# A change to a kernel

A Trainium2 kernel in raw Bass. Each change is traced through the code before it is run; then its result is given, and at the end why.

## The inputs

The reference program's inputs, by name, type and shape:

~~~text
x: float32 [6250, 512]
src: int32 [106250]
dst: int32 [106250]
L0_gnn_Wq: float32 [512, 512]
L0_gnn_bq: float32 [512]
L0_gnn_Wv: float32 [512, 512]
L0_gnn_bv: float32 [512]
L0_gnn_Wg: float32 [512, 512]
L0_gnn_bg: float32 [512]
L0_gnn_gamma: float32 [512]
L0_gnn_beta: float32 [512]
~~~

## The kernel

This version passes the check below. Parts that the changes do not touch are left out, as marked.

~~~python
from contextlib import ExitStack
import numpy as np
import concourse.bass as bass
from concourse import mybir
F32 = mybir.dt.float32
F32R = mybir.dt.float32r
F16 = mybir.dt.float16
BF16 = mybir.dt.bfloat16
I32 = mybir.dt.int32
U32 = mybir.dt.uint32
U16 = mybir.dt.uint16
ALU = mybir.AluOpType
ACT = mybir.ActivationFunctionType
AX = mybir.AxisListType
P = 128
LEAD = 18
BIG = 4096.0
UP = 1024.0
PAIR = 520
PI = float(np.pi)
TURN_HI = 6.28125
TURN_MID = float(np.float32(2 * np.pi - 6.28125))
TURN_LO = float(2 * np.pi - 6.28125 - TURN_MID)
ROUND = 12582912.0
HALF_PI = float(np.float32(np.pi / 2))
def done(n):
    return n + (1 + LEAD)
def freed(n, depth):
    return n + (1 + LEAD - depth)
def build_layer(nc, x, x_turned, src_by_chunk, dst_by_chunk, dst_flat, edges, Wq, bq, Wv, bv, Wg, bg, gamma, beta, out):
    N, D = x.shape
    E = edges
    B = D // P
    TILES = -(-N // P)
    FULL = N // P
    TAIL = N - FULL * P
    CHUNKS = -(-E // P)
    GROUPS = -(-CHUNKS // P)
    GROUP = 9
    HIST_TILES = -(-CHUNKS // (3 * GROUP))
    SCALED = HIST_TILES + 3
# ... lines 42 to 52 stand in the diff
    NORM_EPS = 1e-10
    QV_RING = 3
    STEPS = TILES * PER_TILE
    HEAD, DRAIN = 18, 24
    def qv_at(t):
        return 16 * (min(t, V_FIRST) - QV_RING) // 3 + 3 * max(0, t - V_FIRST)
# ... lines 59 to 64 left out
    SIN_AT = COS_END + 6
    def sin_at(t):
        return SIN_AT + 3 * t
    SIN_END = sin_at(TILES - 1) + 3
    OUT_AT = SIN_END + 6
    def out_at(n):
# ... lines 71 to 77 stand in the diff
    own_values = nc.dram_tensor("own_rows_plus_values", [TILES * P, D], F32).ap()
    ctx = ExitStack()
    with ctx:
        def sb(name, shape, dt):
            return ctx.enter_context(nc.sbuf_tensor(name, shape, dt))
        def sem(name):
            return ctx.enter_context(nc.semaphore(name))
        def bank(name):
# ... lines 86 to 92 stand in the diff
        with nc.sbuf_tensor("operands_raw", [P, 8, D], F32) as operands_raw:
            pass
        operands = sb("operands", [P, 8, D], F32R)
        stage = sb("stage", [P, 6, D], F32)
        combine = sb("combine", [P, D], F32)
        bias = sb("bias", [P, 2, D], F32)
        extra_row = sb("extra_row", [P, PAIR], F32)
        extra_hot = sb("extra_hot", [P, P], BF16)
        extra_index = sb("extra_index", [P, 1], U32)
# ... lines 102 to 108 stand in the diff
        squares_out = sb("squares_out", [P, D], BF16)[:, :]
        row_square = sb("row_square", [P, TILES], F32)
# ... lines 111 to 117 stand in the diff
        cos_sin_v = sb("cos_sin_v", [P, 2 * TILES], F32)
        dinv = sb("dinv", [P, TILES], F32)
        cos_sin = sb("cos_sin", [P, 2 * TILES], F32)
        row_sum = sb("row_sum", [P, TILES], F32)
        schedule = sb("schedule", [1, 3 * TILES], I32)
        stats = sb("stats", [P, 6, 8], F32)
# ... lines 124 to 142 left out
        bias_raw = nodes[:, 12 * D:13 * D]
        neg = nodes[:, 40 * D:40 * D + COLS]
        degrees = nodes[:, 42 * D:42 * D + P]
        late = 44 * D
# ... lines 147 to 156 left out
        twice_room = pairs[:, :, :].rearrange("p a d -> p (a d)")
        dst_mod2, dst_div2 = (twice_room[:, n * COLS:(n + 1) * COLS].bitcast(BF16).rearrange("p (c two) -> p c two", two=2)
                              for n in range(2))
        hot_room = stage[:, 2:6, :].rearrange("p a d -> p (a d)")
        mod_hot = [hot_room[:, h * GROUP * 64:(h + 1) * GROUP * 64].bitcast(BF16).rearrange("p (c j) -> p c j", j=P)
                   for h in range(2)]
        DIVW = TILES + 1
        div_base = 2 * GROUP * 64
        div_hot = [hot_room[:, div_base + h * GROUP * DIVW // 2:div_base + (h + 1) * GROUP * DIVW // 2]
                   .bitcast(BF16).rearrange("p (c j) -> p c j", j=DIVW) for h in range(2)]
        iota_bf = sb("iota_bf", [P, P], BF16)
        zero_bf = sb("zero_bf", [P, P], BF16)
# ... lines 169 to 175 stand in the diff
            return row[:, D:D + 1]
        def pairs_until(t):
            return 0 if t < SCALED else min(t - 3, 10 * (t - SCALED + 1) // 3) if t < TILES else TILES
        def split_until(t):
            return max(0, pairs_until(t) - 1) if t < TILES else TILES
        FACTOR_GROUPS = [(0, HIST_TILES, SCALED - 1), (HIST_TILES, 40, SCALED + 7), (40, 45, SCALED + 11), (45, TILES, TILES)]
        def factors_for(n):
            return 1 + sum(n >= b for a, b, t in FACTOR_GROUPS)
        def plain(ap):
            return ap.bitcast(F32)
        def tile_of(ap, t, w=D):
            return ap[:, t * w:(t + 1) * w] if isinstance(t, int) else ap[:, bass.ds(t * w, w)]
        def dram_rows(ap, t, r):
            return ap[t * P:t * P + r, :] if isinstance(t, int) else ap[bass.ds(t * P, r), :]
# ... lines 190 to 193 left out
        def column(ap, c):
            return ap[:, c:c + 1] if isinstance(c, int) else ap[:, bass.ds(c, 1)]
        s = {}
        for name in (
            "setup_done", "dst_loaded", "src_loaded", "nat_loaded", "bias_loaded", "src_kept",
            "pair_hi", "pair_split", "pair_scaled", "factors_ready", "own_scaled", "squared", "dst_placed", "own_summed", "x_hi", "x_split", "combined_stored",
            "combine_loaded", "m_split", "v_kept", "q_biased", "rows_bias_loaded",
            "moment_split", "o_turned", "consts_set", "bias_summed", "degrees_flat", "degrees_turned", "chunk_indexed", "extra_indexed", "extra_staged",
            "chunk_summed", "extra_landed", "extra_summed", "raw_rounded",
            "g_summed", "g_x_hi", "g_kept", "degrees_kept", "root_taken",
            "gcn_combined", "q_summed", "q_rect", "q_stats", "q_root", "q_scaled",
            "q_kept", "q_hi", "q_paired", "v_squared", "angle_ready", "cos_sin_ready", "m_summed", "m_hi", "moment_ready",
# ... lines 206 to 208 left out
            "ranges_turned", "schedule_ready", "dst_staged", "bins_used", "bins_ready", "g_x_split",
            "degrees_summed", "dinv_ready", "chunk_hot",
# ... lines 211 to 216 left out
        landed = [sem(f"row_landed{n}") for n in range(RING)]
        g_x_loaded = [sem(f"g_x_loaded{n}") for n in range(4)]
        x_loaded = [sem(f"x_loaded{n}") for n in range(XT_RING)]
        own_stored = [sem(f"own_stored{n}") for n in range(3)]
        v_stored = [sem(f"v_stored{n}") for n in range(3)]
        pair_stored = [sem(f"pair_stored{n}") for n in range(PAIRS)]
# ... lines 223 to 227 left out
        def wait_apart(eng, semaphore, value):
            value = eng.to_reg(value) if not isinstance(value, int) else value
            eng.wait_ge(s["setup_done"], 1)
            eng.wait_ge(semaphore, value)
        def surplus_of(eng, seq):
            return eng.value_load(column(schedule, seq + 2 * TILES), min_val=0, max_val=CHUNKS - 1)
        def surplus_range(eng, seq):
            return (eng.value_load(column(schedule, seq), min_val=0, max_val=CHUNKS - 1),
                    eng.value_load(column(schedule, seq + TILES), min_val=PER_TILE, max_val=CHUNKS - 1 + PER_TILE))
        def chunk_number(seq, k):
            return seq * PER_TILE + k
        def q_tile(t):
# ... lines 240 to 249 stand in the diff
            return operands_f16[:, g % 4, 0:D], operands_f16[:, g % 4, D:2 * D]
        def m_values(g):
            return plain(operands[:, 4 + g % 4, :])
        def q_room(t):
            return stage[:, t % 2, :]
        def v_room(t):
            return stage[:, 3 + v_nth(t) % QV_RING, :]
# ... lines 257 to 263 stand in the diff
                    yield t, q - begin(t)
        @block.sync
        def _(sp):
            def g_load(t):
                if t - XT_RING >= V_FIRST:
                    sp.wait_ge(s["v_summed"], done(v_nth(t - XT_RING)))
# ... lines 270 to 282 left out
            row = lambda v: v.rearrange("(a n) -> a n", a=1).to_broadcast([P, D])
            sp.dma_start(bias[:, 0, :], row(bq)).then_inc(s["bias_loaded"], 16)
            sp.dma_start(bias[:, 1, :], row(bv)).then_inc(s["bias_loaded"], 16)
            sp.dma_start(bias_raw, row(bg)).then_inc(s["bias_loaded"], 16)
            def table_store(t):
                sp.wait_ge(s["pair_scaled"], t + 1)
                sp.wait_ge(s["pair_split"], t + 1)
                sp.dma_start(dram_rows(table, t, P), pairs[:, t % PAIRS, :]).then_inc(pair_stored[t % PAIRS], 16)
            def x_load(t):
                if t < XT_RING:
                    sp.wait_ge(s["v_summed"], done(v_nth(TILES - XT_RING + t)))
# ... lines 294 to 296 left out
            for t in range(0, TILES):
# ... lines 298 to 301 left out
                elif t + XT_RING - TILES < QV_RING:
# ... lines 303 to 305 left out
            for n in range(PAIRS):
                sp.wait_ge(pair_stored[n], 16 * len(range(n, TILES, PAIRS)))
            def combine_load(seq):
                nth = v_nth(seq)
                sp.wait_ge(own_stored[nth % QV_RING], 16 * (nth // QV_RING + 1))
# ... lines 311 to 315 left out
            def combined_load(n):
                sp.wait_ge(o_stored[n % 4], n // 4 * 16)
                sp.wait_ge(s["combined_stored"], n * 16 + 16)
                sp.dma_start(stage[:, 2 + n % 4, :], dram_rows(combined, n, P)).then_inc(oc_loaded[n % 4], 16)
            def out_x_load(n, r):
                sp.wait_ge(s["o_stats2"], freed(n, 2))
                sp.dma_start(stage[0:r, n % 2, :], dram_rows(x, n, r)).then_inc(ox_loaded[n % 2], 16)
            for q in range(-HEAD, STEPS):
                seq, k = q // PER_TILE, q % PER_TILE
                if q >= 0 and k == 10:
                    combine_load(seq)
                for t, at in in_flight(qv_at, TILES, q):
                    if at == 0 and t + QV_RING < TILES:
                        x_load(t + QV_RING)
                if q == ANGLES:
                    for nth in (TILES - 3, TILES - 2, TILES - 1):
                        sp.wait_ge(v_stored[nth % QV_RING], 16 * (nth // QV_RING + 1))
                    sp.wait_ge(s["v_kept"], done(TILES - 1))
                    sp.wait_ge(s["q_biased"], done(TILES - 1))
                    sp.dma_start(bias[:, 1, :], row(bg)).then_inc(s["rows_bias_loaded"], 16)
                    sp.dma_start(bias[:, 0, :], row(gamma)).then_inc(s["rows_bias_loaded"], 16)
# ... lines 337 to 344 left out
                if q == OUT_AT:
                    sp.wait_ge(s["moment_split"], 8)
                    sp.dma_start(bias[:, 1, :], row(beta)).then_inc(s["rows_bias_loaded"], 16)
# ... lines 348 to 355 left out
        def _(pool):
# ... lines 357 to 360 left out
            pool.iota(node_id[:, :], pattern=[[1, P]], base=0, channel_multiplier=0,
                      allow_small_or_imprecise_dtypes=True)
            pool.iota(iota_bf[:, :], pattern=[[1, P]], base=0, channel_multiplier=0,
                      allow_small_or_imprecise_dtypes=True)
            pool.iota(chunk_id, pattern=[[P, GROUPS]], base=0, channel_multiplier=1,
                      allow_small_or_imprecise_dtypes=True)
# ... lines 367 to 373 stand in the diff
            pool.tensor_copy(src_cols[:, :], src_i).then_inc(s["src_kept"], 1)
            def pair_scale(n):
                pool.wait_ge(s["factors_ready"], factors_for(n))
                pool.wait_ge(pair_stored[n % PAIRS], n // PAIRS * 16)
                pool.tensor_copy(scale_of(pairs[:, n % PAIRS, :]), column(row_scale, n)).then_inc(s["pair_scaled"], 1)
            for n in range(TILES):
                pair_scale(n)
            pool.wait_ge(s["setup_done"], 1)
            for n in range(PAIRS):
# ... lines 383 to 413 stand in the diff
                        had = pool.snap(extras_done)
                        wait_apart(pool, s["extra_summed"], had + LEAD)
                        pool.tensor_copy(extra_dst[:, :], column(dst_cols, c)).then_inc(s["extra_staged"], 1)
                        wait_apart(pool, s["extra_staged"], had + (1 + LEAD))
                        pool.tensor_scalar(extra_dst[:, :], extra_dst[:, :], float(seq * P), None, ALU.subtract)
                        pool.tensor_copy(extra_index[:, :], column(src_cols, c))\
                            .then_inc(s["extra_indexed"], 1)
                        wait_apart(pool, s["extra_indexed"], had + (1 + LEAD))
                        pool.indirect_dma_start(
                            out=extra_row[:, :], out_offset=None, in_=table,
# ... lines 424 to 436 stand in the diff
                act.wait_ge(s[name], 16)
                act.copy(hi, raws[n]).then_inc(s["raw_rounded"], 1)
            act.dma_start(raws[0], Wg.rearrange("(k p) n -> p k n", p=P)).then_inc(s["g_raw_loaded"], 16)
            round_weight(0, "g_raw_loaded", g_hi)
            def g_round(t):
                act.wait_ge(g_x_loaded[t % XT_RING], t // XT_RING * 16 + 16)
                act.copy(operands[:, t % XT_RING, :], operands_raw[:, 4 + t % XT_RING, :]).then_inc(s["g_x_hi"], 1)
            def x_round(t):
                act.wait_ge(x_loaded[t % XT_RING], t // XT_RING * 16 + 16)
                act.copy(operands[:, qv_slot(t), :], operands_raw[:, 4 + qv_slot(t), :]).then_inc(s["x_hi"], 1)
            def g_keep(t, n):
                act.wait_ge(s["g_summed"], done(t))
                act.copy(tile_of(nodes, t), banks[3 + n][:, :]).then_inc(s["g_kept"], 1)
            def square(n):
                act.wait_ge(s["g_kept"], done(n))
                act.wait_ge(s["squared"], n)
                act.activation(squares_out, tile_of(nodes, n), ACT.Square, accum_out=column(row_square, n))\
                    .then_inc(s["squared"], 1)
            def pair_hi(n):
                act.wait_ge(s["factors_ready"], factors_for(n))
                act.wait_ge(pair_stored[n % PAIRS], n // PAIRS * 16)
                act.activation(halves(pairs[:, n % PAIRS, :])[0], tile_of(nodes, n), ACT.Copy,
                               scale=column(row_factor, n)).then_inc(s["pair_hi"], 1)
            def v_store(t):
                act.wait_ge(s["v_kept"], done(v_nth(t)))
                act.dma_start(dram_rows(values, t, P), v_room(t)).then_inc(v_stored[v_nth(t) % QV_RING], 16)
            def own_store(t):
                act.wait_ge(s["own_summed"], done(v_nth(t)))
                act.dma_start(dram_rows(own_values, t, P), own_room(t)).then_inc(own_stored[v_nth(t) % QV_RING], 16)
            def v_square(t):
                act.wait_ge(s["v_kept"], done(v_nth(t)))
                if v_nth(t) > 0:
                    act.wait_ge(s["v_squared"], done(v_nth(t) - 1))
                squares = one_hot[:, 0:4, :].rearrange("p a n -> p (a n)") if t >= V_FIRST else squares_out
                act.activation(squares, v_room(t), ACT.Square, accum_out=column(row_v_square, t))\
                    .then_inc(s["v_squared"], 1)
            def q_rectify(t):
                q = q_tile(t)
                act.wait_ge(s["q_biased"], done(t))
                act.activation(q, q, ACT.Relu).then_inc(s["q_rect"], 1)
            def q_root(t):
                st = stats[:, t % 3, :]
                act.wait_ge(s["q_stats"], done(t))
                act.activation(st[:, 2:3], st[:, 1:2], ACT.Sqrt, bias=ln_eps).then_inc(s["q_root"], 1)
            def q_normalise(t):
                q, st = q_tile(t), stats[:, t % 3, :]
                act.wait_ge(s["q_scaled"], done(t))
                act.wait_ge(s["q_paired"], freed(t, 2))
                if t == 0:
                    for n in range(QV_RING):
                        act.wait_ge(own_stored[n], 16 * len(range(n, EARLY_V, QV_RING)))
                act.activation(q_room(t), q, ACT.Relu, scale=st[:, 3:4], bias=st[:, 4:5],
                               accum_out=column(row_sum, t)).then_inc(s["q_kept"], 1)
            def q_first_half(t):
                act.wait_ge(s["q_kept"], done(t))
                act.activation(halves(q_tile(t))[0], q_room(t), ACT.Copy, scale=UP).then_inc(s["q_hi"], 1)
            g_round(0)
            g_round(1)
            for t in range(0, TILES):
# ... lines 496 to 508 left out
                if t == 20:
                    act.wait_ge(s["src_kept"], 1)
# ... lines 511 to 522 left out
                if t > V_FIRST:
                    v_store(t - 1)
                    own_store(t - 1)
                    v_square(t - 1)
                for n in range(min(begun + 2, until), until):
                    pair_hi(n)
            square(FULL)
            for n in range(pairs_until(TILES - 1), TILES):
                pair_hi(n)
# ... lines 532 to 537 stand in the diff
            def m_round(g):
                v_hi, _ = m_parts(g)
                act.wait_ge(s["m_summed"], freed(g, 4))
                act.wait_ge(mv_loaded[g % 4], g // 4 * 16 + 16)
                act.activation(v_hi, m_values(g), ACT.Copy, scale=column(cos_sin_v, g % TILES * 2 + g // TILES))\
                    .then_inc(s["m_hi"], 1)
            def moments_hi(sweep):
                for b in range(B):
                    act.wait_ge(s["moment_ready"], 4 * sweep + b + 1)
                    act.activation(weights[:, 2 * sweep, b, :], stage[:, 2 + b, :], ACT.Copy, scale=moment_down)\
                        .then_inc(s["moment_hi"], 1)
            def o_round(n, slot):
                act.wait_ge(s["o_turned"], done(n))
                act.wait_ge(s["o_products"], freed(n, 2))
                act.copy(operands[:, 2 * slot, :], turned_banks[slot][:, :]).then_inc(s["o_hi"], 1)
            def o_root(n, j, which):
                st = stats[:, j, :]
                act.wait_ge(s[f"o_stats{which}"], done(n))
                act.activation(operands[:, 5 + n % 2, :], stage[:, 2 + j, :], ACT.Square, bias=st[:, 1:2],
                               accum_out=st[:, 2:3]).then_inc(s[f"o_squared{which}"], 1)
                act.wait_ge(s[f"o_squared{which}"], n + 1)
                act.activation(st[:, 2:3], st[:, 2:3], ACT.Sqrt, bias=ln_eps, scale=1.0 / D)\
                    .then_inc(s[f"o_root{which}"], 1)
            def o_last(n, j, r):
                z = stage[0:r, 2 + j, :]
                act.wait_ge(s["o_final"], done(n))
                act.activation(z, z, ACT.Identity, scale=stats[0:r, j, 3:4], bias=stats[0:r, j, 4:5])\
                    .then_inc(s["o_scaled2"], 1)
                act.wait_ge(s["o_scaled2"], done(n))
                act.dma_start(dram_rows(out, n, r), z).then_inc(o_stored[j], 16)
            for q in range(-HEAD, STEPS + DRAIN):
# ... lines 569 to 574 stand in the diff
                    if at == 5 and t < V_FIRST:
                        v_store(t)
# ... lines 577 to 589 stand in the diff
                    act.activation(cos_sin[:, :], cos_sin[:, :], ACT.Sin).then_inc(s["cos_sin_ready"], 1)
                    act.wait_ge(s["cos_sin_ready"], 1)
                    act.activation(cs[:, :, 0:2], cos_sin[:, :].rearrange("p (t c) -> p t c", c=2), ACT.Copy, scale=UP)\
                        .then_inc(s["cs_rounded"], 1)
                    act.wait_ge(s["cs_split"], 1)
                    m_round(0)
# ... lines 596 to 617 left out
        def _(dve):
# ... lines 619 to 629 left out
            for name in ("g_x_split", "bins_ready", "own_summed", "gcn_combined", "x_split", "q_paired",
                         "v_kept", "q_biased", "q_stats", "q_scaled", "m_split", "o_split", "o_norm_ready",
                         "o_stats1", "o_stats2", "o_final", "chunk_hot"):
                dve.sem_inc(s[name], LEAD)
# ... lines 634 to 641 left out
            dve.tensor_copy(dst_cols[:, :], dst_i)
# ... lines 643 to 649 left out
            dve.tensor_tensor(g_lo, raws[0], plain(g_hi), ALU.subtract).then_inc(s["raw_split"], 1)
# ... lines 651 to 654 left out
            def factors(a, b):
# ... lines 656 to 664 left out
            def pair_split(n):
                pair = pairs[:, n % PAIRS, :]
                hi, lo = halves(pair)
                dve.wait_ge(s["pair_hi"], n + 1)
                dve.scalar_tensor_tensor(lo, tile_of(nodes, n), column(row_factor, n), hi, ALU.mult, ALU.subtract)\
                    .then_inc(s["pair_split"], 1)
            def between_tiles(t):
# ... lines 672 to 677 left out
                if t == 1:
                    dve.wait_ge(s["bias_loaded"], 48)
                    dve.tensor_tensor(bias[:, 1, :], bias[:, 1, :], bias_raw, ALU.add).then_inc(s["bias_summed"], 1)
                if 3 <= t < 3 + 4 * B and t % 2:
                    n, b = 1 + (t - 3) // (2 * B), (t - 3) // 2 % B
                    dve.wait_ge(s["raw_rounded"], n + 1)
                    dve.tensor_tensor(weights[:, 2 * n - 1, b, :], raws[n][:, b, :], plain(weights[:, 2 * n - 2, b, :]),
# ... lines 685 to 696 left out
                if t == SCALED - 2:
                    dve.memset(pairs[:, :, D:PAIR], 0.0)
                for group in FACTOR_GROUPS:
                    if group[2] == t:
                        factors(*group[0:2])
# ... lines 702 to 714 left out
                if t == 33:
                    link(dve.tensor_reduce(lim_lo, grid, AX.X, ALU.min))
                    link(dve.tensor_scalar(limit, first_node[:, :], float(P), None, ALU.add))
# ... lines 718 to 728 left out
                if t == 40:
                    link(dve.tensor_scalar(col[0:TILES, 0:1], col[0:TILES, 0:1], BIG, float(CHUNKS - 1), ALU.add, ALU.min))
                    link(dve.tensor_scalar(col[0:TILES, 2:3], col[0:TILES, 0:1], float(PER_TILE), None, ALU.add))
# ... lines 732 to 734 left out
                if t == 44:
                    dve.wait_ge(s["ranges_turned"], 1)
                    dve.tensor_copy(schedule[:, :], banks[7][0:1, 0:3 * TILES]).then_inc(s["schedule_ready"], 1)
                if t == 45:
                    dve.wait_ge(s["schedule_ready"], 1)
                    dve.sem_inc(s["setup_done"], 1)
            def bins(b):
                c0, half = b * GROUP, b % 2
                dve.wait_ge(s["bins_used"], freed(b, 2))
                for hot, twice, count, width in ((div_hot[half], dst_div2, GROUP, DIVW), (mod_hot[half], dst_mod2, GROUP, P)):
# ... lines 745 to 750 left out
            def g_split(t):
                rest, raw = operands[:, 4 + t % XT_RING, :], operands_raw[:, 4 + t % XT_RING, :]
                dve.wait_ge(s["g_x_hi"], done(t))
                dve.tensor_tensor(rest, raw, plain(operands[:, t % XT_RING, :]), ALU.subtract)\
                    .then_inc(s["g_x_split"], 1)
            def x_split(t):
                rest, raw = operands[:, 4 + qv_slot(t), :], operands_raw[:, 4 + qv_slot(t), :]
                dve.wait_ge(s["x_hi"], done(t))
                dve.tensor_tensor(rest, raw, plain(operands[:, qv_slot(t), :]), ALU.subtract)\
                    .then_inc(s["x_split"], 1)
            def v_keep(t):
                nth = v_nth(t)
                dve.wait_ge(v_stored[nth % QV_RING], nth // QV_RING * 16)
                dve.wait_ge(s["v_squared"], freed(nth, QV_RING))
# ... lines 765 to 773 stand in the diff
                dve.wait_ge(own_stored[nth % QV_RING], nth // QV_RING * 16)
                dve.wait_ge(s["g_kept"], done(t))
                dve.wait_ge(s["v_kept"], done(nth))
                dve.scalar_tensor_tensor(own_room(t), q_tile(t), column(own_scale, t), v_room(t), ALU.mult, ALU.add)\
# ... lines 778 to 784 stand in the diff
                link = linked("variance_linked", t, 1)
                dve.wait_ge(s["q_rect"], done(t))
                link(dve.bn_stats(bn_parts[:, j, :], q_tile(t)))
                dve.bn_aggr(stats[:, j, 0:2], bn_parts[:, j, :]).then_inc(s["q_stats"], 1)
            def q_factors(t):
                st = stats[:, t % 3, :]
                link = linked("factors_linked", t, 1)
                dve.wait_ge(s["q_root"], done(t))
# ... lines 793 to 795 left out
            def q_pair(t):
                hi, lo = halves(q_tile(t))
                dve.wait_ge(s["q_hi"], done(t))
                dve.scalar_tensor_tensor(lo, q_room(t), UP, hi, ALU.mult, ALU.subtract).then_inc(s["q_paired"], 1)
            g_split(0)
            g_split(1)
            for t in range(0, TILES):
                if t > V_FIRST:
# ... lines 804 to 812 left out
                if t > V_FIRST:
# ... lines 814 to 817 left out
                    pair_split(n)
            for group in FACTOR_GROUPS:
                if group[2] == TILES:
                    factors(*group[0:2])
            v_keep(FULL)
            own_sum(FULL)
# ... lines 824 to 836 stand in the diff
                        dve.wait_ge(s["v_squared"], done(EARLY_V - 1))
# ... lines 838 to 844 stand in the diff
                    .then_inc(s["chunk_hot"], 1)
            def extra_chunks(seq, surplus):
                with dve.If(surplus > 0):
                    with dve.Fori(0, surplus):
                        had = dve.snap(extras_done)
                        dve.wait_ge(s["extra_summed"], had + LEAD)
# ... lines 851 to 854 left out
            def combine_tile(seq):
                dve.wait_ge(s["combine_loaded"], seq * 16 + 16)
                dve.wait_ge(s["gcn_summed"], done(seq))
                dve.scalar_tensor_tensor(combine[:, :], gcn_banks[seq % 2][:, :], column(dinv, seq), combine[:, :],
                                         ALU.mult, ALU.add).then_inc(s["gcn_combined"], 1)
            h = stage[:, 2, 0:TILES]
            turns = stage[:, 2, 64:64 + TILES]
            pair = cos_sin[:, :].rearrange("p (t c) -> p t c", c=2)
            def spread_extremes():
                dve.wait_ge(s["q_kept"], done(TILES - 1))
                dve.wait_ge(s["v_squared"], done(TILES - 1))
# ... lines 866 to 884 left out
            def reduce_angles():
# ... lines 886 to 895 left out
                link(dve.tensor_copy(pair[:, :, 1], h))
                link(dve.scalar_tensor_tensor(turns, h, -1.0, h, ALU.mult, ALU.max))
                dve.tensor_scalar(pair[:, :, 0], turns, -1.0, HALF_PI, ALU.mult, ALU.add).then_inc(s["angle_ready"], 1)
            def split_angles():
                dve.wait_ge(s["cs_rounded"], 1)
                dve.tensor_scalar(cos_sin_v[:, :], cos_sin[:, :], v_factor, None, ALU.mult)
                dve.scalar_tensor_tensor(cs[:, :, 2:4], pair, UP, cs[:, :, 0:2], ALU.mult, ALU.subtract)\
                    .then_inc(s["cs_split"], 1)
            def m_split(g):
                v_hi, v_lo = m_parts(g)
                dve.wait_ge(s["m_hi"], done(g))
                dve.scalar_tensor_tensor(v_lo, m_values(g), column(cos_sin_v, g % TILES * 2 + g // TILES), v_hi,
                                         ALU.mult, ALU.subtract).then_inc(s["m_split"], 1)
            def moments(sweep):
                dve.wait_ge(s["m_summed"], done(sweep * TILES + FULL))
                dve.wait_ge(s["rows_bias_loaded"], 32)
                if sweep == 0:
# ... lines 913 to 919 left out
                    link(dve.tensor_tensor(sums[:, :, 2:4], split_sums, plain(sums[:, :, 0:2]), ALU.subtract))
# ... lines 921 to 923 left out
                for b in range(B):
                    at = 2 * b + sweep
                    dve.scalar_tensor_tensor(stage[:, 2 + b, :], bias[:, 1, :], moment_sums[:, at:at + 1],
                                             banks[3 + b][:, :], ALU.mult, ALU.add).then_inc(s["moment_ready"], 1)
                for b in range(B):
                    dve.wait_ge(s["moment_hi"], 4 * sweep + b + 1)
                    dve.scalar_tensor_tensor(weights[:, 2 * sweep + 1, b, :], stage[:, 2 + b, :], moment_down,
                                             plain(weights[:, 2 * sweep, b, :]), ALU.mult, ALU.subtract)\
                        .then_inc(s["moment_split"], 1)
            def o_split(n, slot):
                dve.wait_ge(s["o_hi"], done(n))
                dve.tensor_tensor(operands[:, 2 * slot + 1, :], turned_banks[slot][:, :],
                                  plain(operands[:, 2 * slot, :]), ALU.subtract).then_inc(s["o_split"], 1)
            def o_norm(n, slot):
                st = stats[:, 4 + slot, :]
                pair = cos_sin[:, 2 * n:2 * n + 2]
                link = linked("norm_linked", n, 2)
                dve.wait_ge(s["o_normed"], done(n))
                link(dve.tensor_tensor_reduce(st[:, 0:4].rearrange("p (l c) -> p l c", c=2),
                                              turned_banks[slot][:, 0:4].rearrange("p (l c) -> p l c", c=2),
                                              pair.unsqueeze(1).to_broadcast([P, 2, 2]), 1.0, NORM_EPS,
                                              ALU.mult, ALU.add, st[:, 6:7]))
                link(dve.reciprocal(st[:, 7:8], st[:, 6:7]))
                dve.tensor_scalar(st[:, 4:6], pair, st[:, 7:8], None, ALU.mult).then_inc(s["o_norm_ready"], 1)
            def less_mean(link, j, total):
                link(total)
                return dve.tensor_scalar(stats[:, j, 1:2], stats[:, j, 0:1], -1.0 / D, None, ALU.mult)
            def o_mix(n, j):
                z, slot = stage[:, 2 + j, :], n % 2
# ... lines 953 to 960 left out
                link(dve.scalar_tensor_tensor(z, banks[3 + 2 * slot][:, :], stats[:, 4 + slot, 4:5],
                                              z if n < FULL else combine[:, 0:D], ALU.mult, ALU.add))
# ... lines 963 to 965 left out
            def o_affine(n, j):
                z, st = stage[:, 2 + j, :], stats[:, j, :]
# ... lines 968 to 970 left out
                link(dve.scalar_tensor_tensor(z, z, st[:, 1:2], bias[:, 0, :], ALU.add, ALU.mult))
                link(dve.scalar_tensor_tensor(z, z, st[:, 3:4], bias[:, 1, :], ALU.mult, ALU.add))
                dve.wait_ge(ox_loaded[n % 2], n // 2 * 16 + 16)
                total = dve.scalar_tensor_tensor(z, z, 0.0, stage[:, n % 2, :], ALU.max, ALU.add,
# ... lines 975 to 983 left out
            for q in range(-HEAD, STEPS + DRAIN):
                seq, k = q // PER_TILE, q % PER_TILE
                if 0 <= q < STEPS:
                    if k == AHEAD:
                        surplus = surplus_of(dve, seq)
                    chunk(seq, k)
                    if k == PER_TILE - 1:
                        extra_chunks(seq, surplus)
                    if k == 4 and seq > 0:
                        combine_tile(seq - 1)
                if q == STEPS:
                    combine_tile(FULL)
                for t, at in in_flight(qv_at, TILES, q):
                    if at == 2 and t + 1 < TILES:
                        x_split(t + 1)
                    if at == 4 and t < V_FIRST:
# ... lines 1000 to 1012 stand in the diff
                if q == ANGLES + 1:
                    scale_angles()
                if q == ANGLES + 2:
                    reduce_angles()
                if q == ANGLES + 5:
# ... lines 1018 to 1046 left out
        def _(pe):
            for name in ("g_summed", "bins_used", "chunk_summed", "gcn_summed",
                         "v_summed", "q_summed", "m_summed", "o_turned", "o_normed", "o_products"):
                pe.sem_inc(s[name], LEAD)
            pe.sem_inc(s["extra_summed"], LEAD)
            extras_done = pe.alloc_register("pe_extras")
            pe.reg_mov(extras_done, 0)
            def products(out_ap, pairs, start, stop):
                for n, ((a_hi, a_lo), (b_hi, b_lo)) in enumerate(pairs):
                    pe.matmul(out_ap, a_hi, b_hi, start=start and n == 0, stop=False, skip_group_check=True)
                    pe.matmul(out_ap, a_hi, b_lo, start=False, stop=False, skip_group_check=True)
                    last = pe.matmul(out_ap, a_lo, b_hi, start=False, stop=stop and n == len(pairs) - 1,
# ... lines 1059 to 1079 left out
            def bins(b):
                half = b % 2
                pe.wait_ge(s["bins_ready"], done(b))
                for c in range(GROUP):
                    last = pe.matmul(banks[5][:, 0:TILES], mod_hot[half][:, c, :], div_hot[half][:, c, 0:TILES],
                                     start=False, stop=False, skip_group_check=True)
                last.then_inc(s["bins_used"], 1)
            def g_product(t, n, blocks):
                pairs = [((operands[:, t % XT_RING, b * P:(b + 1) * P], operands[:, 4 + t % XT_RING, b * P:(b + 1) * P]),
                          (g_hi[:, b, :], g_lo[:, b, :])) for b in blocks]
                return products(banks[3 + n][:, :], pairs, blocks[0] == 0, blocks[-1] == B - 1)
            def x_product(bank_, slot, blocks, which):
                pairs = [((operands[:, slot, b * P:(b + 1) * P], operands[:, 4 + slot, b * P:(b + 1) * P]),
                          (weights[:, which, b, :], weights[:, which + 1, b, :])) for b in blocks]
                return products(bank_[:, :], pairs, blocks[0] == 0, blocks[-1] == B - 1)
            def g_tile(t, n):
                pe.wait_ge(s["g_x_split"], done(t))
                pe.wait_ge(s["g_kept"], freed(t, 2))
# ... lines 1098 to 1108 left out
                if t >= V_FIRST:
                    if t == V_FIRST:
                        pe.wait_ge(s["raw_split"], 1 + 2 * B)
                    pe.wait_ge(s["v_kept"], freed(v_nth(t), 2))
                    x_product(v_bank(t), t % XT_RING, range(B), 2).then_inc(s["v_summed"], 1)
            pe.wait_ge(s["raw_split"], 1)
            pe.matmul(banks[5][:, 0:P], zero_bf[:, :], zero_bf[:, :], start=True, stop=False,
                      skip_group_check=True)
# ... lines 1117 to 1123 stand in the diff
                        pe.wait_ge(s["v_kept"], done(EARLY_V - 1))
                pe.wait_ge(s["chunk_hot"], done(chunk_number(seq, k)))
                pe.matmul(gcn_banks[seq % 2][:, :], one_hot[:, k % HOT, :], hi, start=k == 0, stop=False,
                          skip_group_check=True)
                pe.matmul(gcn_banks[seq % 2][:, :], one_hot[:, k % HOT, :], lo, start=False, stop=False,
                          skip_group_check=True).then_inc(s["chunk_summed"], 1)
            def end_tile(seq, surplus):
                with pe.If(surplus > 0):
                    with pe.Fori(0, surplus):
                        had = pe.snap(extras_done)
                        pe.wait_ge(s["extra_ready"], had + 1)
                        hi, lo = halves(extra_row)
                        pe.matmul(gcn_banks[seq % 2][:, :], extra_hot[:, :], hi, start=False, stop=False,
                                  skip_group_check=True)
                        pe.matmul(gcn_banks[seq % 2][:, :], extra_hot[:, :], lo, start=False, stop=False,
# ... lines 1139 to 1142 left out
            def qv_step(t, at):
                j, slot = t % QV_RING, qv_slot(t)
                if at == 0:
                    pe.wait_ge(s["x_split"], done(t))
                    if t == 1:
                        pe.wait_ge(s["g_kept"], done(FULL))
                    if t == 2:
                        pe.wait_ge(s["setup_done"], 1)
                    if t >= QV_RING:
                        pe.wait_ge(s["q_biased"], freed(t, QV_RING))
                        if t < V_FIRST:
                            pe.wait_ge(s["v_kept"], freed(v_nth(t), QV_RING))
                    if t == 0:
                        pe.wait_ge(s["raw_split"], 1 + 2 * B)
                if t >= V_FIRST:
# ... lines 1158 to 1182 left out
            def m_products(g, blocks):
                t, sweep = g % TILES, g // TILES
                r = rows_of(t)
                f_hi, f_lo = halves(q_tile(t))
# ... lines 1187 to 1220 left out
            def o_turn(n, slot):
                pe.wait_ge(s["o_split"], freed(n, 2))
                pe.wait_ge(s["o_norm_ready"], freed(n, 2))
                for b in range(B):
                    block, cols = turned_banks[slot][:, b * P:(b + 1) * P], slice(b * P, (b + 1) * P)
                    hi, lo = halves(q_tile(n))
                    pe.matmul(block, hi[:, cols], ident_h[:, :], start=True, stop=False)
                    last = pe.matmul(block, lo[:, cols], ident_h[:, :], start=False, stop=True)
                last.then_inc(s["o_turned"], 1)
            def o_pairs(slot, blocks):
                hi, lo = operands[:, 2 * slot, :], operands[:, 2 * slot + 1, :]
                return [(hi[:, b * P:(b + 1) * P], lo[:, b * P:(b + 1) * P]) for b in blocks]
            def o_norms(n, slot, b):
                both = turned_banks[slot]
                (hi, lo), = o_pairs(slot, [b])
                pe.matmul(both[:, 0:4], hi, sums[:, b, :], start=b == 0, stop=False, skip_group_check=True)
                return pe.matmul(both[:, 0:2], lo, sums[:, b, 0:2], start=False, stop=b == B - 1,
                                 skip_group_check=True)
            def o_product(which, slot, blocks):
                pairs = [(f, (weights[:, 2 * which, b, :], weights[:, 2 * which + 1, b, :]))
                         for b, f in zip(blocks, o_pairs(slot, blocks))]
                return products(banks[3 + 2 * slot + which][:, :], pairs, blocks[0] == 0, blocks[-1] == B - 1)
# ... lines 1243 to 1263 left out
            for q in range(-HEAD, STEPS + DRAIN):
                seq, k = q // PER_TILE, q % PER_TILE
# ... lines 1266 to 1285 left out
                if 0 <= q < STEPS:
                    if k == AHEAD:
                        surplus = surplus_of(pe, seq)
                    chunk(seq, k)
                    if k == PER_TILE - 1:
                        end_tile(seq, surplus)
# ... lines 1292 to 1321 left out
~~~

## The check

Each version is built for the chip and then run in the instruction-level simulator with its race detector on. The run must end, and the outputs must be finite and agree with the reference within bounds. A version can fail by a data race, a semaphore race, a deadlock, NaN or inf, wrong values, a read of memory that it has not written, or a refusal by the build. The simulator fills memory that was never written with NaN and refuses most reads of bytes that still belong to an earlier tile.

## Change 1, to the kernel above

~~~diff
--- before.py
+++ after.py
@@ -42,11 +42,12 @@
     V_FIRST = HIST_TILES + 1
     EARLY_V = TILES - V_FIRST
     PER_TILE = 18
-    RING = 9
+    RING = 13
+    LAID = 4
     HOT = 6
     PAIRS = 4
     AHEAD = 12
-    LAY_OUT = 11
+    LAY_OUT = 1
     COLS = GROUPS * P
     XT_RING = 4
     LN_EPS = 1e-5
@@ -71,7 +72,7 @@
         return OUT_AT + 7 * n
     assert B == 4 and TAIL and FULL == 48 and out_at(FULL) + 7 < STEPS and qv_at(0) >= -HEAD
     assert 3 * GROUP * HIST_TILES <= COLS and CHUNKS + PER_TILE <= COLS
-    assert PER_TILE % RING == 0 and PER_TILE % HOT == 0
+    assert RING == 9 + PAIRS and RING <= LEAD and PER_TILE % HOT == 0
     table = nc.dram_tensor("scaled_g", [TILES * P, PAIR], F32).ap()
     values = nc.dram_tensor("values", [TILES * P, D], F32).ap()
     combined = nc.dram_tensor("gcn_plus_values", [TILES * P, D], F32).ap()
@@ -86,7 +87,7 @@
             return ctx.enter_context(nc.psum_tensor(name, [P, D], F32))
         nodes = sb("nodes", [P, TILES * D], F32)
         weights = sb("weights", [P, 4, B, D], F32R)
-        gathered = sb("gathered", [P, RING * PAIR], F32R)
+        gathered = sb("gathered", [P, 9 * PAIR], F32R)
         pairs = sb("pairs", [P, PAIRS, PAIR], F32)
         with nc.sbuf_tensor("operands_f16", [P, 8, 2 * D], F16) as operands_f16:
             pass
@@ -102,7 +103,7 @@
         extra_dst = sb("extra_dst", [P, 1], F32)
         src_cols = sb("src_cols", [P, COLS], U16)
         dst_cols = sb("dst_cols", [P, COLS], F32)
-        index_slots = sb("index_slots", [P, 2 * PER_TILE], U32)
+        index_slots = sb("index_slots", [P, LAID * PER_TILE], U32)
         one_hot = sb("one_hot", [P, HOT, P], BF16)
         ident = sb("ident", [P, P], F32)
         node_id = sb("node_id", [P, P], F32)
@@ -111,7 +112,7 @@
         row_scale = sb("row_scale", [P, TILES], F32)
         row_factor = sb("row_factor", [P, TILES], F32)
         own_scale = sb("own_scale", [P, TILES], F32)
-        dst_slots = sb("dst_slots", [P, 2 * PER_TILE], F32)
+        dst_slots = sb("dst_slots", [P, LAID * PER_TILE], F32)
         dst_in_tile = sb("dst_in_tile", [P, 2 * PER_TILE], F32)
         ident_h = sb("ident_h", [P, P], F16)
         row_v_square = sb("row_v_square", [P, TILES], F32)
@@ -169,7 +170,8 @@
         raws = [nodes[:, (32 + n * B) * D:(32 + (n + 1) * B) * D].rearrange("p (k n) -> p k n", n=D)
                 for n in range(3)]
         g_hi, g_lo = (gathered[:, n * B * D:(n + 1) * B * D].rearrange("p (b d) -> p b d", d=D) for n in range(2))
-        row_ring = [gathered[:, n * PAIR:(n + 1) * PAIR] for n in range(RING)]
+        row_ring = [gathered[:, n * PAIR:(n + 1) * PAIR].bitcast(F32) for n in range(RING - PAIRS)]
+        row_ring += [pairs[:, n, :] for n in range(PAIRS)]
         def halves(row):
             return row[:, 0:D // 2].bitcast(F16), row[:, D // 2:D].bitcast(F16)
         def scale_of(row):
@@ -240,10 +242,13 @@
             return tile_of(nodes, t)
         def out_late(n, at):
             return at if n < FULL else at + max(0, STEPS - 7 - out_at(FULL))
-        LAST_TILES = {TILES - 2: {7: 3, 9: 4, 10: 5, 12: 6, 13: 7, 15: 9, 16: 10, 17: 11},
-                      TILES - 1: {7: 2, 9: 3, 10: 4, 12: 5, 13: 6, 15: 7, 16: 8, 17: 9}}
-        def q_late(t, at):
-            return at if t < V_FIRST else LAST_TILES[t][at] if t in LAST_TILES else at - 3
+        Q_EVENTS = ("bias", "rectify", "variance", "root", "factors", "normalise", "half", "pair")
+        WITH_V = dict(zip(Q_EVENTS, (10, 12, 13, 15, 16, 18, 19, 20)))
+        WITHOUT_V = dict(zip(Q_EVENTS, (5, 7, 8, 10, 11, 13, 14, 15)))
+        LAST_TILES = {TILES - 2: dict(zip(Q_EVENTS, (3, 4, 5, 7, 8, 10, 11, 12))),
+                      TILES - 1: dict(zip(Q_EVENTS, (2, 3, 4, 5, 6, 7, 8, 9)))}
+        def q_event(t, name):
+            return LAST_TILES.get(t, WITHOUT_V if t >= V_FIRST else WITH_V)[name]
         def v_nth(t):
             return t - V_FIRST if t >= V_FIRST else t + EARLY_V
         def m_parts(g):
@@ -257,7 +262,7 @@
         def v_bank(t):
             return gcn_banks[t % 2] if t >= V_FIRST else banks[2 + t % QV_RING]
         def own_room(t):
-            return stage[:, v_nth(t) % QV_RING, :] if t >= V_FIRST else pairs[:, v_nth(t) % QV_RING, 0:D]
+            return stage[:, v_nth(t) % QV_RING, :] if t >= V_FIRST else q_tile(t)
         def in_flight(begin, tiles, q):
             for t in range(tiles):
                 if 0 <= q - begin(t) <= DRAIN:
@@ -367,7 +372,6 @@
             pool.iota(first_node[:, :], pattern=[[P, TILES]], base=0, channel_multiplier=0,
                       allow_small_or_imprecise_dtypes=True)
             pool.memset(zero_bf[:, :], 0.0).then_inc(s["consts_set"], 1)
-            pool.sem_inc(s["chunk_indexed"], LEAD)
             pool.sem_inc(s["extra_indexed"], LEAD)
             pool.sem_inc(s["extra_staged"], LEAD)
             pool.wait_ge(s["src_loaded"], 16)
@@ -383,31 +387,17 @@
                 pool.wait_ge(pair_stored[n], 16 * len(range(n, TILES, PAIRS)))
             extras_done = pool.alloc_register("pool_extras")
             pool.reg_mov(extras_done, 0)
-            def lay_out(seq):
-                first = pool.value_load(column(schedule, seq), min_val=0, max_val=CHUNKS - 1)
-                surplus = surplus_of(pool, seq)
-                at = seq % 2 * PER_TILE
-                if seq >= 2:
-                    pool.wait_ge(s["chunk_hot"], done(chunk_number(seq - 2, PER_TILE - 1)))
-                    pool.wait_ge(s["dst_placed"], seq - 1)
-                pool.tensor_copy(dst_slots[:, at:at + PER_TILE], dst_cols[:, bass.ds(first, PER_TILE)])\
-                    .then_inc(s["dst_staged"], 1)
-                pool.tensor_copy(index_slots[:, at:at + PER_TILE], src_cols[:, bass.ds(first, PER_TILE)])\
-                    .then_inc(s["chunk_indexed"], 1)
-                return surplus
-            def gather_tile(seq, surplus):
-                at = seq % 2 * PER_TILE
+            def gather_tile(seq):
+                at = seq % LAID * PER_TILE
                 pool.wait_ge(s["chunk_indexed"], done(seq))
-                following = None
                 for k in range(PER_TILE):
-                    if k == LAY_OUT and seq + 1 < TILES:
-                        following = lay_out(seq + 1)
                     if chunk_number(seq, k) >= RING:
                         pool.wait_ge(s["chunk_summed"], freed(chunk_number(seq, k), RING))
                     pool.indirect_dma_start(
-                        out=plain(row_ring[k % RING]), out_offset=None, in_=table,
+                        out=row_ring[chunk_number(seq, k) % RING], out_offset=None, in_=table,
                         in_offset=bass.IndirectOffsetOnAxis(ap=index_slots[:, at + k:at + k + 1], axis=0)
-                    ).then_inc(landed[k % RING], 16)
+                    ).then_inc(landed[chunk_number(seq, k) % RING], 16)
+                surplus = surplus_of(pool, seq)
                 with pool.If(surplus > 0):
                     first, end = surplus_range(pool, seq)
                     with pool.Fori(first + PER_TILE, end) as c:
@@ -424,13 +414,11 @@
                             in_offset=bass.IndirectOffsetOnAxis(ap=extra_index[:, :], axis=0)
                         ).then_inc(s["extra_landed"], 16)
                         pool.reg_add(extras_done, extras_done, 1)
-                return following
-            surplus = lay_out(0)
             for seq in range(0, TILES):
-                surplus = gather_tile(seq, surplus)
+                gather_tile(seq)
         @block.scalar
         def _(act):
-            for name in ("g_x_hi", "g_kept", "q_rect", "q_root", "x_hi", "q_hi", "v_squared",
+            for name in ("chunk_indexed", "g_x_hi", "g_kept", "q_rect", "q_root", "x_hi", "q_hi", "v_squared",
                          "q_kept", "m_hi", "o_hi", "o_root1", "o_root2", "o_scaled2"):
                 act.sem_inc(s[name], LEAD)
             def round_weight(n, name, hi):
@@ -532,6 +520,20 @@
             v_store(FULL)
             own_store(FULL)
             v_square(FULL)
+            def lay_out(seq):
+                first = act.value_load(column(schedule, seq), min_val=0, max_val=CHUNKS - 1)
+                at = seq % LAID * PER_TILE
+                if seq >= LAID:
+                    act.wait_ge(s["chunk_hot"], done(chunk_number(seq - LAID, PER_TILE - 1)))
+                    act.wait_ge(s["dst_placed"], seq - LAID + 1)
+                act.copy(dst_slots[:, at:at + PER_TILE], dst_cols[:, bass.ds(first, PER_TILE)])\
+                    .then_inc(s["dst_staged"], 1)
+                act.copy(index_slots[:, at:at + PER_TILE], src_cols[:, bass.ds(first, PER_TILE)])\
+                    .then_inc(s["chunk_indexed"], 1)
+            act.wait_ge(s["setup_done"], 1)
+            act.wait_ge(s["src_kept"], 1)
+            for seq in range(LAID - 1):
+                lay_out(seq)
             def store_combined(seq):
                 act.wait_ge(s["gcn_combined"], done(seq))
                 act.dma_start(dram_rows(combined, seq, P), combine[:, 0:D]).then_inc(s["combined_stored"], 16)
@@ -569,6 +571,8 @@
                 seq, k = q // PER_TILE, q % PER_TILE
                 if 0 < q < STEPS and seq > 0 and k == 6:
                     store_combined(seq - 1)
+                if 0 < q < STEPS and k == LAY_OUT and seq + LAID - 2 < TILES:
+                    lay_out(seq + LAID - 2)
                 for t, at in in_flight(qv_at, TILES, q):
                     if at == 1 and t + 1 < TILES:
                         x_round(t + 1)
@@ -577,13 +581,13 @@
                         v_square(t)
                     if at == 6 and t < V_FIRST:
                         own_store(t)
-                    if at == q_late(t, 9):
+                    if at == q_event(t, "rectify"):
                         q_rectify(t)
-                    if at == q_late(t, 12):
+                    if at == q_event(t, "root"):
                         q_root(t)
-                    if at == q_late(t, 15):
+                    if at == q_event(t, "normalise"):
                         q_normalise(t)
-                    if at == q_late(t, 16):
+                    if at == q_event(t, "half"):
                         q_first_half(t)
                 if q == ANGLES + 2:
                     act.wait_ge(s["angle_ready"], 1)
@@ -765,9 +769,6 @@
                 dve.wait_ge(s["v_summed"], done(nth))
                 dve.tensor_tensor(v_room(t), v_bank(t)[:, :], bias[:, 1, :], ALU.add).then_inc(s["v_kept"], 1)
             def own_sum(t):
-                if t == 0:
-                    for n in range(PAIRS):
-                        dve.wait_ge(pair_stored[n], 16 * len(range(n, TILES, PAIRS)))
                 if t == V_FIRST:
                     dve.wait_ge(s["own_scaled"], 1)
                 nth = v_nth(t)
@@ -778,7 +779,8 @@
                     .then_inc(s["own_summed"], 1)
             def q_bias(t):
                 dve.wait_ge(s["q_summed"], done(t))
-                dve.wait_ge(s["own_summed"], done(v_nth(t)))
+                nth = v_nth(t)
+                dve.wait_ge(own_stored[nth % QV_RING], 16 * (nth // QV_RING + 1))
                 dve.tensor_tensor(q_tile(t), banks[5 + t % QV_RING][:, :], bias[:, 0, :], ALU.add).then_inc(s["q_biased"], 1)
             def q_variance(t):
                 j = t % 3
@@ -824,13 +826,13 @@
             for n in range(split_until(TILES - 1), TILES):
                 pair_split(n)
             def place_in_tile(seq):
-                at = seq % 2 * PER_TILE
+                at, laid = seq % 2 * PER_TILE, seq % LAID * PER_TILE
                 dve.wait_ge(s["dst_staged"], seq + 1)
-                dve.tensor_scalar(dst_in_tile[:, at:at + PER_TILE], dst_slots[:, at:at + PER_TILE], float(seq * P), None,
+                dve.tensor_scalar(dst_in_tile[:, at:at + PER_TILE], dst_slots[:, laid:laid + PER_TILE], float(seq * P), None,
                                   ALU.subtract).then_inc(s["dst_placed"], 1)
             def chunk(seq, k):
                 n = chunk_number(seq, k)
-                row = plain(row_ring[k % RING])
+                row = row_ring[n % RING]
                 if k == 0:
                     if seq == 0:
                         place_in_tile(0)
@@ -838,7 +840,7 @@
                     dve.wait_ge(s["dst_placed"], seq + 1)
                 if k == PER_TILE - 1 and seq + 1 < TILES:
                     place_in_tile(seq + 1)
-                dve.wait_ge(landed[k % RING], seq * (16 * PER_TILE // RING) + 16 * (k // RING + 1))
+                dve.wait_ge(landed[n % RING], 16 * (n // RING + 1))
                 dve.wait_ge(s["chunk_summed"], freed(n, HOT))
                 dve.tensor_scalar(one_hot[:, k % HOT, :], iota_bf[:, :],
                                   column(dst_in_tile, seq % 2 * PER_TILE + k), scale_of(row), ALU.is_equal, ALU.mult)\
@@ -1000,13 +1002,13 @@
                         v_keep(t)
                     if at == 5 and t < V_FIRST:
                         own_sum(t)
-                    if at == q_late(t, 7):
+                    if at == q_event(t, "bias"):
                         q_bias(t)
-                    if at == q_late(t, 10):
+                    if at == q_event(t, "variance"):
                         q_variance(t)
-                    if at == q_late(t, 13):
+                    if at == q_event(t, "factors"):
                         q_factors(t)
-                    if at == q_late(t, 17):
+                    if at == q_event(t, "pair"):
                         q_pair(t)
                 if q == ANGLES:
                     spread_extremes()
@@ -1117,7 +1119,7 @@
             for t in range(0, TILES):
                 g_tile(t, t % 2)
             def chunk(seq, k):
-                hi, lo = halves(row_ring[k % RING])
+                hi, lo = halves(row_ring[chunk_number(seq, k) % RING])
                 if k == 0:
                     pe.wait_ge(s["gcn_combined"], freed(seq, 2))
                     if seq == 0:
~~~

### Trace

1. The diff, in order.
- RING 9→13, LAID=4, LAY_OUT 11→1, and the RING assert changes.
- `gathered` stays at 9 rows. `row_ring` gains the four `pairs` rows.
- `index_slots` and `dst_slots` grow to LAID*18 columns.
- `q_late` is replaced by `q_event` tables, moving eight q events on DVE and ACT.
- `own_room` for early tiles moves from `pairs` to `q_tile(t)` in `nodes`.
- Pool loses `lay_out` and the LEAD on `chunk_indexed`; gathers use n % 13.
- ACT gains `lay_out` (three before the loop, one per tile at k==1) and the LEAD.
- `own_sum` loses its `pair_stored` waits. `q_bias` waits `own_stored` instead of `own_summed`.
- `place_in_tile`, both `chunk` functions and the `landed` waits are re-indexed.

2. Ring of 13. Gather n waits `chunk_summed` at freed(n,13) = n+6. The semaphore starts at 18, so chunks 0..n-13 are summed. For n=13 the wait is 19: chunk 0 is done. DVE waits `landed[n % RING]` at 16*(n//13+1): chunk 0 needs 16, chunk 13 needs 32, and chunk 881 (slot 10, n//13=67) needs 1088. One gather is in flight per slot, as the Trainium skill's DMA page demands for a shared semaphore. The count closes.

3. Do rows 9..12 collide with table stores from `pairs`? Pool runs `pool.wait_ge(pair_stored[n], 16 * len(range(n, TILES, PAIRS)))` for all four before any gather. Those stores followed `pair_scaled` and `pair_split`, and early own sums no longer live there. This is closed by that loop.

4. Own sums in place. `own_sum(t)` reads and writes q_tile(t) at at=5, and ACT stores it at at=6. `q_bias(t)` at at=10 waits `own_stored[nth % QV_RING]` at 16*(nth//3+1), the count of that very store. The overwrite comes after the DMA has read the tile. Dropping `own_summed` loses nothing, since the store itself waited for it.

5. `lay_out` on ACT. The prologue lays 0, 1, 2. At q=1 (seq=0, k=1) the loop calls lay_out(0+4-2) = lay_out(2) a second time; lay_out(3) comes at q=19. So `chunk_indexed` runs one high: done(3)=22 is met by the repeated tile 2. Can the gather of tile 3 read unwritten slots? Chunk 54 also waits for chunk 41 on PE. PE reaches q=41 only after x tiles whose `x_round` ACT issues after q=19, for example x_round(8) at q=22, used by PE at qv_at(8)=26. In-order ACT completion thus orders the slot write. The repeat of tile 2 is likewise ahead of x_round(4) at q=1, and chunk 36 needs chunk 23. The excess count is a weakness, but for these tiles a chain through other semaphores covers it.

6. Reuse of slots: lay_out(s) waits `chunk_hot` for the last chunk of s-4 and `dst_placed` at s-3, so both readers are finished. `src_cols` is covered by `src_kept`, and the schedule and `dst_cols` by `setup_done`. The U16→U32 copy on ACT passes through fp32, exact for values of 16 bits; the Trainium skill does not say whether this dtype pair is refused.

7. The event tables, steady part. Early tiles sit 16/3 apart: bias at 10, and PE reuses a q bank three tiles later, 16 steps on. Late tiles sit 3 apart: bias at 5, reuse at 9. For `normalise(t)`, the wait is `act.wait_ge(s["q_paired"], freed(t, 2))`, which is t+17, while pair(m) brings the semaphore to m+19; so pair(t-2) must be done. With WITHOUT_V, normalise(t) falls at 13. Tile t-2 started 6 steps earlier, so its half lies at 14-6=8 and its pair at 15-6=9, both before 13. The steady part closes.

8. The last tiles. Let b = qv_at(46); V_FIRST is HIST_TILES+1, and `(HIST_TILES, 40, ...)` keeps it below 46, so tiles 47 and 48 begin at b+3 and b+6.
- Tile 46, WITHOUT_V: normalise b+13, half b+14, pair b+15.
- Tile 47: normalise b+3+10 = b+13, half b+14, pair b+15.
- Tile 48: normalise b+6+7 = b+13, half b+14, pair b+15.

At q=b+13 ACT runs, in t order, q_normalise(46), (47) and (48). Normalise(47) needs pair(45), whose half is at b-3+14 = b+11 and pair at b+12: fine. Normalise(48) needs `q_paired` ≥ 48+17 = 65, which is pair(46).

9. Can pair(46) happen? `q_pair(46)` has `dve.wait_ge(s["q_hi"], done(46))`, incremented only by `q_first_half(46)` on ACT. That call stands at q=b+14, later in ACT's own stream than the blocked normalise(48). ACT is one in-order instruction stream, so the wait holds back the instruction that would satisfy it. The LEAD of 18 is already counted: 65 is reached only by 47 pairs.

10. Was this safe before? Old tile 46 had normalise b+12 and half b+13; tile 48 had normalise b+6+7 = b+13. At b+13 the loop handles t=46 first, so its half preceded normalise(48), and DVE's pair at b+14 could meet the wait. The new table moved tile 46's half to b+14 but left 48's normalise at b+13. The cycle is new and certain.

11. Remaining places. Stats reuse: q_factors(48) at b+12 follows q_root(48) at b+11 on ACT, after normalise(45) at b-3+13 = b+10. `q_event` keeps each event in tile order. PE and DVE chunks use the same n % 13 row as the gather.

12. Weighing. The repeated lay_out(2) makes `chunk_indexed` and `dst_staged` run high, but for the tiles traced other waits order the accesses. The fault that every schedule meets is ACT waiting at normalise(48) for pair(46), which needs ACT's later half(46). PE, DVE and the output phase then starve behind `q_kept`. The forecast is a deadlock; a build refusal of the integer copy on ACT is a lesser possibility.

Verdict before the run: it deadlocks (chance of passing: 4 in 100).

### Result

The version deadlocked.

~~~text
DeadlockException: Deadlock detected!
simulate(): machine quiescent with 25 timeline(s) still parked — deadlock:
  core 0 I-14434: parked on SemWait { wait: SyncWait { sync_type: semaphore, id: 146, ant_name: Some("q_kept"), wait_mode: sem_ge_imm, wait_value: Some(67), wait_reg: None }, receive_overhead_ns: 11 }
  core 0 I-23634: parked on SemWait { wait: SyncWait { sync_type: semaphore, id: 184, ant_name: Some("spread_step"), wait_mode: sem_ge_imm, wait_value: Some(1), wait_reg: None }, receive_overhead_ns: 29 }
  core 0 I-2872: parked on SemWait { wait: SyncWait { sync_type: semaphore, id: 131, ant_name: Some("chunk_summed"), wait_mode: sem_ge_imm, wait_value: Some(229), wait_reg: None }, receive_overhead_ns: 8 }
  core 0 I-459: parked on SemWait { wait: SyncWait { sync_type: semaphore, id: 118, ant_name: Some("m_split"), wait_mode: sem_ge_imm, wait_value: Some(19), wait_reg: None }, receive_overhead_ns: 0 }
  core 0 I-9746: parked on SemWait { wait: SyncWait { sync_type: semaphore, id: 148, ant_name: Some("q_paired"), wait_mode: sem_ge_imm, wait_value: Some(65), wait_reg: None }, receive_overhead_ns: 8 }
[cut]
~~~

## Trying a fix

Steps 8 and 9 of the trace hold: `q_paired` at 65 is normalise(48) waiting for pair(46). `q_kept` at 67 is `spread_extremes`, probably ahead of pair(46) on DVE, so tile 46 needs its half and its pair one step earlier. Step 5's repeated `lay_out(2)` goes too.

~~~diff
--- before.py
+++ after.py
@@ -246,5 +246,6 @@
         WITH_V = dict(zip(Q_EVENTS, (10, 12, 13, 15, 16, 18, 19, 20)))
         WITHOUT_V = dict(zip(Q_EVENTS, (5, 7, 8, 10, 11, 13, 14, 15)))
-        LAST_TILES = {TILES - 2: dict(zip(Q_EVENTS, (3, 4, 5, 7, 8, 10, 11, 12))),
+        LAST_TILES = {TILES - 3: dict(zip(Q_EVENTS, (5, 7, 8, 10, 11, 12, 13, 14))),
+                      TILES - 2: dict(zip(Q_EVENTS, (3, 4, 5, 7, 8, 9, 10, 11))),
                       TILES - 1: dict(zip(Q_EVENTS, (2, 3, 4, 5, 6, 7, 8, 9)))}
         def q_event(t, name):
@@ -572,5 +573,5 @@
                 if 0 < q < STEPS and seq > 0 and k == 6:
                     store_combined(seq - 1)
-                if 0 < q < STEPS and k == LAY_OUT and seq + LAID - 2 < TILES:
+                if 0 < q < STEPS and seq > 0 and k == LAY_OUT and seq + LAID - 2 < TILES:
                     lay_out(seq + LAID - 2)
                 for t, at in in_flight(qv_at, TILES, q):
~~~

With b = qv_at(46), ACT now issues half(46) at b+13 before normalise(48), and DVE has pair(46) at b+14. Normalise(47) at b+12 needs pair(45), which DVE has at b+12 after half(45) at b+11. Tile 3 is still laid at q=19, so the counts become exact. The left-out ANGLES may be earlier than inferred, and the deadlock may have hidden a later race in the larger ring or the fourfold slots. Chance of passing: 77 in 100.

The patched version passed the check.

The run confirms the cure: with half(46) at b+13, ACT passes normalise(48) and the run ends; a chip was not tried. Each event keeps its wait; tile 46 gives up one step of the later timing. Tile 47's shift was not required by the cycle traced, and neither it nor the `seq > 0` guard was tested alone. That `spread_extremes` stood ahead of pair(46) is inferred from the parked `q_kept` wait at 67, since the value of `ANGLES` is left out. The patch moved half(46) and pair(46) together, so the run does not show whether the earlier half alone would have been enough.

## Why change 1 failed

The deciding rule comes from the code: a wait must not precede, in one engine's stream, an instruction that the awaited increment depends on. Before the change t order at one step protected these lines, since half(46) came ahead of normalise(48). Two pages of the Trainium skill add that ScalarE is strict FIFO and that unsatisfiable waits hang, so a chip would be expected to hang too (not run).

The trace in hindsight. Steps 8 and 9 decided it, and they hold. Step 5 rightly saw `lay_out(2)` issued twice, in `range(LAID - 1)` and again at q=1. The patched version drops the repeat, so `chunk_indexed` and `dst_staged` no longer run one high; no message shown names the repeat as a fault. Step 6's doubt about the U16 to U32 copy on ACT is settled for the build, since both versions ran.

To carry over. When a pipeline's step tables are re-timed, tabulate the absolute step of every event for the tiles on both sides of each change of table, and check that no engine reaches a wait before an instruction in its own stream which the awaited increment depends on.
